# A change to a kernel

A Trainium2 kernel in raw Bass. Each change is traced through the code before it is run; then its result is given, and at the end why.

## The inputs

The reference program's inputs, by name, type and shape:

~~~text
x: float32 [32, 256, 512]
ctx_512: float32 [32, 256, 256]
L0_xattn_Wq: float32 [512, 512]
L0_xattn_bq: float32 [512]
L0_xattn_Wk: float32 [256, 512]
L0_xattn_bk: float32 [512]
L0_xattn_Wv: float32 [256, 512]
L0_xattn_bv: float32 [512]
L0_xattn_gamma: float32 [512]
L0_xattn_beta: float32 [512]
L1_xattn_Wq: float32 [512, 512]
L1_xattn_bq: float32 [512]
L1_xattn_Wk: float32 [256, 512]
L1_xattn_bk: float32 [512]
L1_xattn_Wv: float32 [256, 512]
L1_xattn_bv: float32 [512]
L1_xattn_Wo: float32 [512, 512]
L1_xattn_bo: float32 [512]
~~~

## The kernel

This version passes the check below. Parts that the changes do not touch are left out, as marked.

~~~python
from contextlib import ExitStack
import concourse.bass as bass
from concourse import mybir
F32 = mybir.dt.float32
F32R = mybir.dt.float32r
ALU = mybir.AluOpType
ACT = mybir.ActivationFunctionType
AX_X = mybir.AxisListType.X
P = 128
BANKS = 8
LOWEST = -3.4028235e38
EPS = 1e-6
FRONT = {"xT", "cT", "rb", "y", "s0", "rs", "wc", "pr"}
def tiles(name, n):
    return [(name, k) for k in range(n)]
STEADY = (tiles("xT", 4) + tiles("cT", 2) + tiles("y", 2) + tiles("nT", 4) + tiles("rb", 1) + tiles("s0", 2)
          + tiles("y1", 2) + [("wc", 0), ("rs", 0), ("wc", 1)] + tiles("s1", 2) + tiles("pr", 2) + tiles("pt", 2)
          + [("pr", 2), ("pc", 0), ("pr", 3), ("pc", 1)] + tiles("out", 4))
PREP0 = tiles("wqT0", 4) + tiles("wkT0", 2) + tiles("wqk0", 2) + tiles("u0", 1)
# ... lines 20 to 33 left out
BANK = place_banks()
def front_only(order):
    return [t for t in order if t[0] in FRONT]
def insert_after(order, tile, extra):
    at = order.index(tile) + 1
    return order[:at] + extra + order[at:]
FIRST = insert_after(insert_after(insert_after(front_only(STEADY), ("y", 1), PREP1A), ("s0", 1), PREP1B),
                     ("pr", 3), PREP1C)
FIRST = PREP0 + FIRST
LATE = (2, 3)
BANK["late", 2], BANK["late", 3] = 0, 1
BEFORE_LAST = [t for t in STEADY if t[0] != "out" or t[1] not in LATE]
LAST = insert_after([t for t in STEADY if t[0] not in FRONT], ("y1", 1), [("late", 2)])
LAST = insert_after(LAST, ("s1", 1), [("late", 3)])
class Iteration:
    def __init__(self, pairs, known, j=None):
        self.pairs, self.known, self.j = pairs, known, j
        self.front = j is not None or known < pairs
        self.back = j is not None or known > 0
        self.parity = known % 2
        self.before_last, self.last = j is None and known == pairs - 1, j is None and known == pairs
    def times(self, per, plus):
        return self.known * per + plus if self.j is None else self.j * (2 * per) + (self.known * per + plus)
# ... lines 57 to 62 stand in the diff
            return sum(1 for t in order[:end] if BANK[t] == b)
        if self.j is None and self.known == 0:
            return upto(FIRST, FIRST.index(tile) + 1)
        first, steady = upto(FIRST, len(FIRST)), upto(STEADY, len(STEADY))
        if self.last:
            before = first + (self.known - 2) * steady + upto(BEFORE_LAST, len(BEFORE_LAST))
            return before + upto(LAST, LAST.index(tile) + 1)
        return self.times(steady, first - steady + upto(STEADY, STEADY.index(tile) + 1))
def two_cross_attentions(nc, x, ctx, wq0, bq0, wk0, bk0, wv0, bv0, gamma, beta,
                         wq1, bq1, wk1, bk1, wv1, bv1, wo1, bo1, out):
    S, T, D = x.shape
    M, C = ctx.shape[1:]
    PAIRS = S // 2
    KD, KC = D // P, C // P
    J = 2 * T // P
    RT, RM = T // P, M // P
    SCALE = float(D) ** -0.5
    assert (T, M, D, C) == (256, 256, 512, 256) and wq0.shape == (D, D)
# ... lines 81 to 83 left out
    with ExitStack() as whole:
        def sb(name, shape, dt=F32, scope=whole):
            return scope.enter_context(nc.sbuf_tensor(name, shape, dt))
        def pair(name, shape, scope=whole):
            return sb(name + "_hi", shape, F32R, scope), sb(name + "_lo", shape, F32R, scope)
        def sem(name):
            return whole.enter_context(nc.semaphore(name))
        psum = [whole.enter_context(nc.psum_tensor(f"bank{b}", [P, 512], F32)) for b in range(BANKS)]
        ident = sb("ident", [P, P])
        ones_r = sb("ones_r", [P, P], F32R)
        WQK = [pair("wqk0", [P, KD, C]), pair("wqk1", [P, KD, C])]
        WV0 = pair("wv0", [P, KC, D])
        WVO = pair("wvo", [P, KC, D])
        terms = [sb("terms0", [P, KD + KC + 1]), sb("terms1", [P, KD + KC + 1])]
        ccol = [t[:, KD:KD + KC + 1] for t in terms]
        u_b = [sb("u0_b", [P, D]), sb("u1_b", [P, D])]
        bv0_b = sb("bv0_b", [P, D])
        gamma_b = sb("gamma_b", [P, D])
        beta_b = sb("beta_b", [P, D])
        gamma_col, bv1_col = sb("gamma_col", [P, KD]), sb("bv1_col", [P, KD])
# ... lines 104 to 109 stand in the diff
        N = sb("n", [P, J, D])
        rs = sb("rs", [P, J])
        prod = [sb("prod0", [P, D]), sb("prod1", [P, D])]
        bias2 = sb("bias2", [P, D])
        w_lo_sum = Y[1][:, 0, :]
        r0 = sb("r0", [P, J])
# ... lines 116 to 123 stand in the diff
        rstd = sb("rstd", [P, J])
        waited = sb("waited", [P, 2])
        minus_half = sb("minus_half", [P, J])
        CT_even, CN_even = pair("cT_even", [P, KC, J * P]), pair("cn_even", [P, J, C])
        with ExitStack() as stage0:
            wq0_sb = sb("wq0_sb", [P, KD, D], scope=stage0)
            wk0_sb = sb("wk0_sb", [P, KC, D], scope=stage0)
            wv0_sb = sb("wv0_sb", [P, KC, D], scope=stage0)
            wqT0 = sb("wqT0", [P, KD, D], scope=stage0)
            wkT0 = sb("wkT0", [P, KD, C], scope=stage0)
        CT_odd, CN_odd = pair("cT_odd", [P, KC, J * P]), pair("cn_odd", [P, J, C])
        W = pair("w", [P, 2, RM, T])
        WC = pair("wc", [P, 2, KC, T])
        CT, CN = [CT_even, CT_odd], [CN_even, CN_odd]
        with ExitStack() as stage1:
            wq1_sb = sb("wq1_sb", [P, KD, D], scope=stage1)
            wqT1 = sb("wqT1", [P, KD, D], scope=stage1)
            wk1_sb = sb("wk1_sb", [P, KC, D], scope=stage1)
            wkT1 = sb("wkT1", [P, KD, C], scope=stage1)
            wv1_sb = sb("wv1_sb", [P, KC, D], scope=stage1)
            wvT1 = sb("wvT1", [P, KD, C], scope=stage1)
            wo1_sb = sb("wo1_sb", [P, KD, D], scope=stage1)
            bo1_b = sb("bo1_b", [P, D], scope=stage1)
            bq0_b = sb("bq0_b", [P, D], scope=stage1)
            bk0_b = sb("bk0_b", [P, D], scope=stage1)
            bq1_b = sb("bq1_b", [P, D], scope=stage1)
            bk1_b = sb("bk1_b", [P, D], scope=stage1)
            betaq = sb("betaq", [P, KD], scope=stage1)
            dots = [sb(f"dots{n}", [P, KD + KC + 1], scope=stage1) for n in range(2)]
        NT = pair("nT", [P, KD, J * P])
        Y1 = pair("y1", [P, KC, J * P])
        PT = pair("pt", [P, 2, RM, T])
        PC = pair("pc", [P, 2, KC, T])
        E1 = sb("e1", [P, 2, RT, M])
        R = sb("r", [P, J, D])
        filled = [sem(f"filled{b}") for b in range(BANKS)]
        emptied = [sem(f"emptied{b}") for b in range(BANKS)]
        x_loaded = [sem("x_even_loaded"), sem("x_odd_loaded")]
        ctx_loaded = sem("ctx_loaded")
        last_stored = sem("last_stored")
        ROWS = 4
        rows_in_or_stored = sem("rows_in_or_stored")
        wq0_loaded = [sem(f"wq0_block{k}_loaded") for k in range(KD)]
        loaded = {n: sem(f"{n}_loaded") for n in
                  ("wk0", "wv0", "rows0", "rows1", "cols", "wq1", "wk1", "wv1", "wo1")}
        ident_ready, consts_ready, zeroed = sem("ident_ready"), sem("consts_ready"), sem("zeroed")
        wv0_hi, wv0_ready, gscale_ready = sem("wv0_rounded"), sem("wv0_ready"), sem("gscale_ready")
        dots_ready, u_ready, c_ready = sem("dots_ready"), sem("u_ready"), sem("c_ready")
        bvwo_ready, beta_added = sem("bvwo_ready"), sem("beta_added_to_bo")
        prep_hi = sem("prep_hi")
# ... lines 174 to 186 stand in the diff
            return psum[BANK[tile]]
        def wait_filled(eng, it, name, k=0):
            eng.wait_ge(filled[BANK[name, k]], it.fill((name, k)))
        def wait_emptied(eng, it, name, k=0):
            eng.wait_ge(emptied[BANK[name, k]], it.fill((name, k)))
        before_last = Iteration(PAIRS, PAIRS - 1)
        def residual_of(it):
            return XN[1 - before_last.parity] if it.last else R
        def run(eng, iteration):
            iteration(Iteration(PAIRS, 0))
            with eng.Fori(0, (PAIRS - 2) // 2) as j:
                iteration(Iteration(PAIRS, 1, j))
                iteration(Iteration(PAIRS, 2, j))
            iteration(Iteration(PAIRS, PAIRS - 1))
            iteration(Iteration(PAIRS, PAIRS))
        @block.sync
        def _(sp):
            def known_early(it, value):
                if it.j is not None:
# ... lines 206 to 213 left out
            sp.dma_start(wk0_sb[:], wk0.rearrange("(k p) e -> p k e", p=P)).then_inc(loaded["wk0"], 16)
            for t, v in ((bq0_b, bq0), (bk0_b, bk0)):
                sp.dma_start(t[:], v.partition_broadcast(P)).then_inc(loaded["rows0"], 16)
            sp.dma_start(XN[0][:], rows_of(x_rows, 0)).then_inc(x_loaded[0], 16)
            sp.dma_start(ctxn[:], rows_of(ctx_rows, 0)).then_inc(ctx_loaded, 16)
            sp.dma_start(wv0_sb[:], wv0.rearrange("(k p) e -> p k e", p=P)).then_inc(loaded["wv0"], 16)
            for t, v in ((bv0_b, bv0), (gamma_b, gamma), (beta_b, beta), (bo1_b, bo1)):
                sp.dma_start(t[:], v.partition_broadcast(P)).then_inc(rows_in_or_stored, 16)
            sp.dma_start(wq1_sb[:], wq1.rearrange("(k p) e -> p k e", p=P)).then_inc(loaded["wq1"], 16)
            for t, v in ((bq1_b, bq1), (bk1_b, bk1)):
                sp.dma_start(t[:], v.partition_broadcast(P)).then_inc(loaded["rows1"], 16)
            with nc.allow_non_contiguous_dma("two vectors, one element per partition"):
                for t, v in ((gamma_col, gamma), (bv1_col, bv1)):
                    sp.dma_start(t[:], by_partition(v)).then_inc(loaded["cols"], 16)
            sp.dma_start(wk1_sb[:], wk1.rearrange("(k p) e -> p k e", p=P)).then_inc(loaded["wk1"], 16)
# ... lines 229 to 236 stand in the diff
                if it.back and not it.last:
# ... lines 238 to 244 stand in the diff
                        .then_inc(x_loaded[1 - it.parity], 16)
                    sp.wait_ge(filled[BANK["cT", KC - 1]], cT_filled)
                    sp.wait_ge(cn_lo, cn_cut)
                    sp.dma_start(ctxn[:], rows_of(ctx_rows, upcoming)).then_inc(ctx_loaded, 16)
                if it.back and not it.before_last and not it.last:
                    for j in range(J):
                        sp.wait_ge(emptied[BANK["out", j]], out_made[j])
                    sp.dma_start(rows_of(out_rows, finished), R[:]).then_inc(rows_in_or_stored, 16)
                if it.last:
                    for j in range(J):
                        wait_emptied(sp, *((it, "late", j) if j in LATE else (before_last, "out", j)))
                    sp.dma_start(rows_of(out_rows, (PAIRS - 2) * J * P), R[:]).then_inc(rows_in_or_stored, 16)
                    for j in range(J):
                        wait_emptied(sp, it, "out", j)
                        start = ((PAIRS - 1) * J + j) * P
                        sp.dma_start(out_rows[start:start + P, :], residual_of(it)[:, j, :]).then_inc(last_stored, 16)
            run(sp, iteration)
            sp.wait_ge(rows_in_or_stored, 16 * (ROWS + PAIRS - 1))
            sp.wait_ge(last_stored, 16 * J)
        @block.tensor
        def _(pe):
            def begin(it, name, k=0):
                n = it.fill((name, k))
                if it.j is not None or n > 1:
                    pe.wait_ge(emptied[BANK[name, k]], n - 1)
                return at((name, k))
            def end(mm, name, k=0):
                mm.then_inc(filled[BANK[name, k]], 1)
# ... lines 273 to 306 left out
            def prepare0(it):
                pe.wait_ge(ident_ready, 2)
                for k in range(KD):
                    pe.wait_ge(wq0_loaded[k], 16)
                    for e in range(KD):
                        mm = pe.transpose(at(("wqT0", e))[:, k * P:(k + 1) * P], wq0_sb[:, k, e * P:(e + 1) * P],
# ... lines 313 to 318 left out
                spread(it, "u0", terms[0])
# ... lines 320 to 343 left out
            def transpose_inputs(it):
                xn = XN[it.parity]
                pe.wait_ge(x_loaded[it.parity], it.loads())
# ... lines 347 to 365 left out
            def spread_r0(it):
                pe.wait_ge(r0s_ready, it.times(1, 1))
                spread(it, "rb", r0s)
            def scores0(it):
                ct = CT[it.parity]
# ... lines 371 to 374 left out
                for b in range(2):
                    dst = begin(it, "s0", b)
                    for mt in range(RM):
                        m0 = b * M + mt * P
                        part = dst[:, mt * T:(mt + 1) * T]
                        terms = []
                        for c in range(KC):
                            terms += passes([h[:, c, m0:m0 + P] for h in ct],
                                            [h[:, c, b * T:(b + 1) * T] for h in Y])
                        mm = product(part, terms)
                    end(mm, "s0", b)
            def scores1(it):
                ct = CT[1 - it.parity]
                for c in range(KC):
                    wait_emptied(pe, it, "y1", c)
                for b in range(2):
                    dst = begin(it, "s1", b)
                    for tt in range(RT):
                        t0 = b * T + tt * P
# ... lines 394 to 398 left out
                    end(mm, "s1", b)
            def weigh(it, name, b, cn, probs):
                dst = begin(it, name, b)
                for ct in range(KC):
                    terms = []
                    for mt in range(RM):
                        terms += passes([h[:, b * RM + mt, ct * P:(ct + 1) * P] for h in cn],
                                        [h[:, b, mt, :] for h in probs])
                    mm = product(dst[:, ct * T:(ct + 1) * T], terms)
                end(mm, name, b)
            def weigh0(it, b):
                pe.wait_ge(w_lo, it.times(2 * RM, (b + 1) * RM))
                if b == 0:
                    pe.wait_ge(cn_lo, it.times(1, 1))
                weigh(it, "wc", b, CN[it.parity], W)
            def row_sums(it):
                pe.wait_ge(w_lo_added, it.times(1, 1))
                dst = begin(it, "rs")
                end(product(dst[:], [(ones_r[:], W[0][:, :, mt, :]) for mt in range(RM)] + [(ones_r[:], w_lo_sum)]),
                    "rs")
            def transpose_probs(it, b):
                wait_emptied(pe, it, "s1", b)
                transposes(it, "pt", b, [E1[:, b, tt, mt * P:(mt + 1) * P] for mt in range(RM) for tt in range(RT)])
            def apply(it, name, j, source, left, right):
                b, tt = divmod(j, RT)
# ... lines 424 to 430 left out
            def iteration(it):
                begin_it = it.j is None and it.known == 0
                if begin_it:
                    prepare0(it)
                if it.front:
                    transpose_inputs(it)
                    project(it, "y", "xT", WQK[0], XT)
                if begin_it:
                    prepare1a(it)
                if it.back:
                    transpose_n(it)
                if it.front:
                    spread_r0(it)
                    scores0(it)
                if begin_it:
                    prepare1b(it)
                if it.back:
# ... lines 448 to 450 left out
                if it.front:
# ... lines 452 to 454 left out
                if it.back:
# ... lines 456 to 458 left out
                if it.front:
                    if begin_it:
# ... lines 461 to 463 left out
                if it.back:
                    transpose_probs(it, 0)
                    transpose_probs(it, 1)
                for b in range(2):
                    if it.front:
                        apply(it, "pr", 2 + b, "wc", WC, WV0)
                    if it.back:
                        wait_emptied(pe, it, "pt", b)
                        weigh(it, "pc", b, CN[1 - it.parity], PT)
                if begin_it:
                    prepare1c(it)
                if it.back:
# ... lines 476 to 481 left out
        def _(act):
            def round_bank(it, name, k, dst, bias=None):
                wait_filled(act, it, name, k)
                if bias is not None:
                    i = act.activation(dst, at((name, k))[:], ACT.Identity, bias=bias)
                else:
                    i = act.activation(dst, at((name, k))[:], ACT.Copy)
                i.then_inc(hi[name] if name in hi else prep_hi, 1)
            def copy_bank(it, name, k, dst):
                wait_filled(act, it, name, k)
                act.activation(dst, at((name, k))[:], ACT.Copy).then_inc(emptied[BANK[name, k]], 1)
            def two(t, g):
                return t[:, 2 * g:2 * g + 2, :].rearrange("p k c -> p (k c)")
            def round_weights(it, L, k, scale):
                g, h = divmod(k, 2)
                wait_filled(act, it, f"wqk{L}", g)
                act.activation(WQK[L][0][:, k, :], at((f"wqk{L}", g))[:, h * C:(h + 1) * C], ACT.Copy,
                               scale=scale).then_inc(prep_hi, 1)
            def prepare0(it):
# ... lines 501 to 505 left out
                copy_bank(it, "u0", 0, u_b[0][:])
# ... lines 507 to 509 left out
                    copy_bank(it, "wqT1", e, wqT1[:, e, :])
                for g in range(2):
                    copy_bank(it, "wkT1", g, two(wkT1, g))
            def prepare1b(it):
                for g in range(2):
                    copy_bank(it, "wvT1", g, two(wvT1, g))
                act.wait_ge(gscale_ready, 1)
                for k in range(KD):
                    round_weights(it, 1, k, gscale[:, k:k + 1])
            def cut_v0(it):
                act.wait_ge(loaded["wv0"], 16)
                act.activation(WV0[0][:], wv0_sb[:], ACT.Copy).then_inc(wv0_hi, 1)
            def prepare1c(it):
                copy_bank(it, "u1", 0, u_b[1][:])
                act.wait_ge(c_ready, 2)
                for c in range(KC):
# ... lines 526 to 535 stand in the diff
                    act.wait_ge(rinv0_ready, it.times(2, b + 1))
                    for mt in range(RM):
                        q = b * RM + mt
                        act.activation(W[0][:, b, mt, :], E0[:, b, mt, :], ACT.Copy,
# ... lines 540 to 548 stand in the diff
            def bias_of_rows(it, j):
                wait_emptied(act, it, "rs")
                act.activation(bias[j], bv0_b[:], ACT.Copy, scale=rs[:, j:j + 1]).then_inc(bias_ready, 1)
            def row_terms(it, blocks):
                for j in blocks:
# ... lines 554 to 559 stand in the diff
                begin_it = it.j is None and it.known == 0
                if begin_it:
                    prepare0(it)
                if it.front:
                    for k in range(KD):
                        round_bank(it, "xT", k, XT[0][:, k, :])
                    for c in range(KC):
                        round_bank(it, "cT", c, CT[it.parity][0][:, c, :])
                    act.wait_ge(ctx_loaded, it.times(16, 16))
# ... lines 569 to 574 stand in the diff
                    prepare1a(it)
                if it.back:
                    for k in range(KD):
                        round_bank(it, "nT", k, NT[0][:, k, :])
# ... lines 579 to 591 stand in the diff
                    if begin_it:
                        act.wait_ge(rows_in_or_stored, 16 * ROWS)
                    for b in range(2):
                        round_bank(it, "wc", b, halves(WC[0], b))
                        bias_of_rows(it, b)
                    for j in range(2, J):
                        bias_of_rows(it, j)
                if it.back:
                    softmax1(it)
                if begin_it:
                    prepare1c(it)
                if it.back:
                    for b in range(2):
# ... lines 605 to 610 stand in the diff
            counted = {"prep": 0, "dots": 0}
            def low(it, name, k, dst, high, bias=None, per=0, back=0):
                dve.wait_ge(hi[name], it.times(per, k + 1 - back * per))
                src = at((name, k))[:]
                if bias is not None:
                    i = dve.scalar_tensor_tensor(dst, src, bias, high.bitcast(F32), ALU.add, ALU.subtract)
                else:
                    i = dve.tensor_tensor(dst, src, high.bitcast(F32), ALU.subtract)
                i.then_inc(emptied[BANK[name, k]], 1)
            def low_weights(it, name, k, parts, bank_parts, scales):
                counted["prep"] += len(parts)
                dve.wait_ge(prep_hi, counted["prep"])
                for (high, lo), src, scale in zip(parts, bank_parts, scales):
                    i = dve.scalar_tensor_tensor(lo, src, scale, high.bitcast(F32), ALU.mult, ALU.subtract)
                i.then_inc(emptied[BANK[name, k]], 1)
            def low_wqk(it, L, scale_of):
                for g in range(KD // 2):
                    bank = at((f"wqk{L}", g))
# ... lines 629 to 631 left out
            def dot(dst, a, b):
# ... lines 633 to 636 left out
                i = dve.tensor_tensor_reduce(N[:, n % J, :], a, b, 1.0, 0.0, ALU.mult, ALU.add, dst)
# ... lines 638 to 643 left out
            def wk_bq(L, wk, bq, bk):
# ... lines 645 to 648 left out
                dve.tensor_scalar(ccol[L], dots[L][:, KD:], SCALE, None, ALU.mult).then_inc(c_ready, 1)
            def prepare0(it):
                for e in (1, 3):
                    wait_filled(dve, it, "wqT0", e)
                    dve.tensor_copy(wqT0[:, e, :], at(("wqT0", e))[:]).then_inc(emptied[BANK["wqT0", e]], 1)
                wait_filled(dve, it, "wkT0", 1)
                dve.tensor_copy(wkT0[:, 2:4, :].rearrange("p k c -> p (k c)"), at(("wkT0", 1))[:])\
                   .then_inc(emptied[BANK["wkT0", 1]], 1)
# ... lines 657 to 663 left out
                dve.tensor_scalar(terms[0][:, :KD], dots[0][:, :KD], SCALE, None, ALU.mult).then_inc(u_ready, 1)
                low_wqk(it, 0, lambda k: SCALE)
            def prepare1a(it):
                dve.wait_ge(loaded["cols"], 16 * 2)
                dve.tensor_scalar(gscale[:], gamma_col[:], SCALE, None, ALU.mult).then_inc(gscale_ready, 1)
                dve.wait_ge(rows_in_or_stored, 16 * ROWS)
                dve.tensor_tensor(bo1_b[:], bo1_b[:], beta_b[:], ALU.add).then_inc(beta_added, 1)
            def cut_v0(it):
                dve.wait_ge(wv0_hi, 1)
                dve.tensor_tensor(WV0[1][:], wv0_sb[:], WV0[0][:].bitcast(F32), ALU.subtract).then_inc(wv0_ready, 1)
            def row_terms1(it):
# ... lines 675 to 679 left out
                dve.tensor_tensor(terms[1][:, :KD], dots[1][:, :KD], gscale[:], ALU.mult).then_inc(u_ready, 1)
                wait_filled(dve, it, "q1")
                dve.tensor_tensor(bq1_b[:], at(("q1", 0))[:], bq1_b[:], ALU.add).then_inc(emptied[BANK["q1", 0]], 1)
            def beta_wq1(it):
                dve.wait_ge(rows_in_or_stored, 16 * ROWS)
                for e in range(KD):
                    wait_emptied(dve, it, "wqT1", e)
                    dot(betaq[:, e:e + 1], wqT1[:, e, :], beta_b[:])
                dots_done()
            def prepare1b(it):
                low_wqk(it, 1, lambda k: gscale[:, k:k + 1])
            def column_terms1(it):
                wait_emptied(dve, it, "q1")
                dve.wait_ge(loaded["wk1"], 16)
                wk_bq(1, wk1_sb, bq1_b, bk1_b)
            def finish_beta(it):
                dve.wait_ge(beta_added, 1)
                wait_filled(dve, it, "bo1")
                dve.tensor_tensor(beta_b[:], at(("bo1", 0))[:], bo1_b[:], ALU.add)\
                   .then_inc(emptied[BANK["bo1", 0]], 1)
# ... lines 700 to 715 stand in the diff
                    if b == 0:
                        wait_emptied(dve, it, "rb")
                    wait_filled(dve, it, "s0", b)
                    dve.memset(waited[:, b:b + 1], 0.0)
# ... lines 720 to 746 stand in the diff
                    q = slice(b * RM, (b + 1) * RM)
                    dve.reciprocal(rinv0[:, q], sum0[:, q]).then_inc(rinv0_ready, 1)
                for b in range(2):
                    for mt in range(RM):
                        q = b * RM + mt
                        dve.wait_ge(hi["w"], it.times(2 * RM, q + 1))
                        dve.scalar_tensor_tensor(W[1][:, b, mt, :], E0[:, b, mt, :], rinv0[:, q:q + 1],
                                                 W[0][:, b, mt, :].bitcast(F32), ALU.mult, ALU.subtract)\
                           .then_inc(w_lo, 1)
            def output(it, j, name="out", pair_of=None):
                wait_filled(dve, it, name, j)
                dve.wait_ge(resid_ready, (pair_of or it).times(J, j + 1 - J))
                r = residual_of(pair_of or it)
                dve.scalar_tensor_tensor(r[:, j, :], at((name, j))[:], rinv1[:, j:j + 1], r[:, j, :],
                                         ALU.mult, ALU.add).then_inc(emptied[BANK[name, j]], 1)
            def norm_and_output(it):
                xn = XN[it.parity]
                def add(j):
                    wait_filled(dve, it, "pr", j)
                    dve.wait_ge(x_biased, it.times(J, j + 1))
                    dve.tensor_tensor(xn[:, j, :], at(("pr", j))[:], xn[:, j, :], ALU.add)\
                       .then_inc(emptied[BANK["pr", j]], 1)
# ... lines 769 to 771 left out
                def aggregate(b):
                    for j in range(b * RT, (b + 1) * RT):
                        dve.bn_aggr(mv[:, j, :], stats[:, j, :]).then_inc(mv_ready, 1)
                    dve.wait_ge(mv_ready, it.times(J, (b + 1) * RT))
                    q = slice(b * RT, (b + 1) * RT)
                    dve.tensor_scalar(var_eps[:, q], mv[:, q, 1], EPS, None, ALU.add).then_inc(var_ready, 1)
                def normalise(j):
                    dve.wait_ge(rstd_ready, it.times(2, j // RT + 1))
                    dve.tensor_scalar(N[:, j, :], xn[:, j, :], mv[:, j, 0:1], rstd[:, j:j + 1], ALU.subtract,
                                      ALU.mult).then_inc(n_ready, 1)
                def cut_pc(b):
                    low(it, "pc", b, halves(PC[1], b), halves(PC[0], b), per=2, back=1)
                def cut_pt(b):
                    low(it, "pt", b, halves(PT[1], b), halves(PT[0], b), per=2, back=1)
                if it.front:
                    add(0)
                    statistics(0)
                    add(1)
                if it.back:
                    cut_pt(0)
                    cut_pt(1)
                if it.front:
                    statistics(1)
                if it.back:
                    wait_emptied(dve, it, "s1", 1)
                    if it.last:
                        wait_emptied(dve, it, "late", 3)
                    dve.reciprocal(rinv1[:], sum1[:]).then_inc(rinv1_ready, 1)
                if it.front:
                    dve.wait_ge(stats_ready, it.times(J, RT))
                    add(2)
                    aggregate(0)
                    statistics(2)
                if it.back:
                    cut_pc(0)
                if it.front:
                    if it.back:
# ... lines 809 to 812 left out
                    add(3)
# ... lines 814 to 817 left out
                if it.back:
# ... lines 819 to 822 left out
                if it.back:
                    dve.wait_ge(rinv1_ready, it.times(1, 0))
                    output(it, 0)
                    if it.front and not it.before_last:
                        dve.wait_ge(stats_ready, it.times(J, J))
                    output(it, 1)
                if it.front and not it.before_last:
                    if not it.back:
                        dve.wait_ge(stats_ready, it.times(J, J))
                    aggregate(1)
                    if not it.back:
                        finish_beta(it)
                if it.back and not it.before_last:
                    output(it, 2)
                if it.front and not it.before_last:
                    normalise(2)
                    normalise(3)
                if it.back and not it.before_last:
                    output(it, 3)
            def halves(t, b):
                return t[:, b].rearrange("p k t -> p (k t)")
            def iteration(it):
                begin_it = it.j is None and it.known == 0
                if begin_it:
                    prepare0(it)
                if it.front:
                    for k in range(KD):
# ... lines 850 to 856 stand in the diff
                    prepare1a(it)
                    cut_v0(it)
                if it.back:
                    for k in range(KD):
                        low(it, "nT", k, NT[1][:, k, :], NT[0][:, k, :], per=KD, back=1)
                if it.front:
                    maxima0(it)
                if begin_it:
                    beta_wq1(it)
                if it.front:
                    normalise0(it)
                if begin_it:
                    row_terms1(it)
                if it.back:
                    for c in range(KC):
                        low(it, "y1", c, Y1[1][:, c, :], Y1[0][:, c, :], bias=ccol[1][:, c:c + 1], per=KC, back=1)
                if it.front:
                    wait_filled(dve, it, "rs")
                    for j in range(J):
                        q = slice(j * P, (j + 1) * P)
                        i = dve.tensor_tensor_reduce(halves(E0, 0)[:, q], at(("rs", 0))[:, q], ident[:], 1.0, 0.0,
                                                     ALU.mult, ALU.add, rs[:, j:j + 1])
                    i.then_inc(emptied[BANK["rs", 0]], 1)
                    for b in range(2):
                        low(it, "wc", b, halves(WC[1], b), halves(WC[0], b), per=2)
                if begin_it:
# ... lines 883 to 886 left out
                if it.back:
# ... lines 888 to 891 left out
                if begin_it:
# ... lines 893 to 895 left out
        def _(pool):
# ... lines 897 to 903 left out
            def cut_ctx(it):
                pool.wait_ge(hi["cn"], it.times(1, 1))
                pool.tensor_tensor(CN[it.parity][1][:], ctxn[:], CN[it.parity][0][:].bitcast(F32), ALU.subtract)\
                    .then_inc(cn_lo, 1)
            def bv_wo():
                pool.wait_ge(loaded["wo1"], 16)
                pool.wait_ge(loaded["cols"], 16 * 2)
                pool.wait_ge(u_ready, 2)
                pool.tensor_tensor(wq1_sb[:], wo1_sb[:], bv1_col[:].unsqueeze(2).to_broadcast([P, KD, D]), ALU.mult)\
                    .then_inc(bvwo_ready, 1)
                for half in (2, 1):
                    pool.wait_ge(bvwo_ready, 3 - half)
                    pool.tensor_tensor(wq1_sb[:, 0:half, :], wq1_sb[:, 0:half, :], wq1_sb[:, half:2 * half, :],
                                       ALU.add).then_inc(bvwo_ready, 1)
            def rstds(it):
                for b in range(2):
                    pool.wait_ge(var_ready, it.times(2, b + 1))
                    q = slice(b * RT, (b + 1) * RT)
                    pool.tensor_tensor(rstd[:, q], var_eps[:, q], minus_half[:, q], ALU.pow).then_inc(rstd_ready, 1)
            def row_products(it, blocks):
                for j in blocks:
                    pool.wait_ge(n_ready, it.times(J, j + 1 - J))
# ... lines 926 to 931 stand in the diff
                                   W[1][:, :, 1, :].bitcast(F32), ALU.add).then_inc(w_lo_added, 1)
            def add_bias(it):
                xn = XN[it.parity]
                for j in range(J):
                    pool.wait_ge(bias_ready, it.times(J, j + 1))
                    pool.tensor_tensor(xn[:, j, :], bias[j], xn[:, j, :], ALU.add).then_inc(x_biased, 1)
            def scale_n(it):
                if not it.last:
                    pool.wait_ge(rows_in_or_stored, it.times(16, 16 * (ROWS - 1)))
                r = residual_of(it)
                for j in range(J):
                    pool.wait_ge(n_ready, it.times(J, j + 1 - J))
                    pool.tensor_tensor(r[:, j, :], N[:, j, :], gamma_b[:], ALU.mult).then_inc(scaled_ready, 1)
            def add_beta(it, blocks):
                r = residual_of(it)
                for j in blocks:
# ... lines 948 to 962 stand in the diff
                    add_beta(it, (0, 1))
                if it.j is None and it.known == 0:
                    bv_wo()
                if it.front:
                    add_bias(it)
                if it.back:
                    add_beta(it, (2, 3))
                if it.front:
                    rstds(it)
            def guarded(it):
                if it.j is None and it.known == 0:
                    iteration(it)
                    wait_emptied(pool, it, "u1")
                    wait_emptied(pool, it, "bo1")
                else:
# ... lines 978 to 997 left out
~~~

## The check

Each version is built for the chip and then run in the instruction-level simulator with its race detector on. The run must end, and the outputs must be finite and agree with the reference within bounds. A version can fail by a data race, a semaphore race, a deadlock, NaN or inf, wrong values, a read of memory that it has not written, or a refusal by the build. The simulator fills memory that was never written with NaN and refuses most reads of bytes that still belong to an earlier tile.

## Change 1, to the kernel above

~~~diff
--- before.py
+++ after.py
@@ -57,6 +57,12 @@
     def loads(self):
         n = 16 * (self.known // 2 + 1)
         return n if self.j is None else self.j * 16 + n
+    def next_loads(self):
+        n = 16 * ((self.known + 1) // 2 + 1)
+        return n if self.j is None else self.j * 16 + n
+    @property
+    def more(self):
+        return self.j is not None or self.known < self.pairs - 1
     def fill(self, tile):
         b = BANK[tile]
         def upto(order, end):
@@ -104,6 +110,8 @@
         gscale = sb("gscale", [P, KD])
         XN = [sb("x_even", [P, J, D]), sb("x_odd", [P, J, D])]
         ctxn = sb("ctxn", [P, J, C])
+        with ExitStack() as between_projections:
+            xprod = sb("xprod", [P, J, D], scope=between_projections)
         XT = pair("xT", [P, KD, J * P])
         Y = pair("y", [P, KC, J * P])
         E0 = sb("e0", [P, 2, RM, T])
@@ -116,8 +124,8 @@
         r0s = sb("r0s", [P, J])
         RB = sb("rb", [P, J * P])
         bias = [prod[0][:], prod[1][:], bias2[:], RB[:]]
-        mx0, neg0, sum0, rinv0 = (sb(n, [P, J]) for n in ("mx0", "neg0", "sum0", "rinv0"))
-        r1, mx1, top1, neg1, sum1, rinv1 = (sb(n, [P, J]) for n in ("r1", "mx1", "top1", "neg1", "sum1", "rinv1"))
+        neg0, sum0, rinv0 = (sb(n, [P, J]) for n in ("neg0", "sum0", "rinv0"))
+        r1, r1s, negmx1, neg1, sum1, rinv1 = (sb(n, [P, J]) for n in ("r1", "r1s", "negmx1", "neg1", "sum1", "rinv1"))
         stats = sb("stats", [P, J, 6])
         mv = sb("mv", [P, J, 2])
         var_eps = sb("var_eps", [P, J])
@@ -174,13 +182,13 @@
         hi = {n: sem(f"{n}_hi_ready") for n in ("xT", "cT", "cn", "y", "w", "wc", "nT", "y1", "pt", "pc")}
         cn_lo, w_lo, w_lo_added = sem("cn_lo_ready"), sem("w_lo_ready"), sem("w_lo_added")
         r0_ready, r0s_ready, exp0_ready = sem("r0_ready"), sem("r0s_ready"), sem("exp0_ready")
-        mx0_ready, neg0_ready, rinv0_ready = sem("mx0_ready"), sem("neg0_ready"), sem("rinv0_ready")
+        xprod_ready, r1s_ready = sem("xprod_ready"), sem("r1s_ready")
+        neg0_ready, rinv0_ready = sem("neg0_ready"), sem("rinv0_ready")
         bias_ready, x_biased = sem("bias_ready"), sem("x_biased")
         stats_ready, mv_ready = sem("stats_ready"), sem("mv_ready")
         var_ready, rstd_ready, n_ready = sem("var_ready"), sem("rstd_ready"), sem("n_ready")
         prod_ready, r1_ready = sem("prod_ready"), sem("r1_ready")
-        mx1_ready, top1_ready, neg1_ready, rinv1_ready = (sem("mx1_ready"), sem("top1_ready"),
-                                                          sem("neg1_ready"), sem("rinv1_ready"))
+        negmx1_ready, neg1_ready, rinv1_ready = sem("negmx1_ready"), sem("neg1_ready"), sem("rinv1_ready")
         scaled_ready, resid_ready = sem("scaled_ready"), sem("resid_ready")
         block = whole.enter_context(nc.Block())
         def at(tile):
@@ -229,8 +237,7 @@
             sp.dma_start(wv1_sb[:], wv1.rearrange("(k p) e -> p k e", p=P)).then_inc(loaded["wv1"], 16)
             sp.dma_start(wo1_sb[:], wo1.rearrange("(k p) e -> p k e", p=P)).then_inc(loaded["wo1"], 16)
             def iteration(it):
-                more = it.j is not None or it.known < PAIRS - 1
-                if more:
+                if it.more:
                     upcoming = known_early(it, it.times(J * P, J * P))
                     cT_filled = known_early(it, it.fill(("cT", KC - 1)))
                     cn_cut = known_early(it, it.times(1, 1))
@@ -238,7 +245,7 @@
                     finished = known_early(it, it.times(J * P, -J * P))
                     n_made = known_early(it, it.times(J, 0))
                     out_made = [known_early(it, it.fill(("out", j))) for j in range(J)]
-                if more:
+                if it.more:
                     if it.back:
                         sp.wait_ge(n_ready, n_made)
                     sp.dma_start(XN[1 - it.parity][:], rows_of(x_rows, upcoming))\
@@ -526,10 +533,11 @@
                     round_bank(it, "wvo", c, WVO[0][:, c, :])
             def softmax0(it):
                 for b in range(2):
-                    act.wait_ge(neg0_ready, it.times(2, b + 1))
+                    wait_emptied(act, it, "s0", b)
                     for mt in range(RM):
                         q = b * RM + mt
-                        e = act.activation(E0[:, b, mt, :], E0[:, b, mt, :], ACT.Exp,
+                        act.wait_ge(neg0_ready, it.times(2 * RM, q + 1))
+                        e = act.activation(E0[:, b, mt, :], E0[:, b, mt, :], ACT.Exp, scale=-1.0,
                                            bias=neg0[:, q:q + 1], accum_out=sum0[:, q:q + 1])
                     e.then_inc(exp0_ready, 1)
                 for b in range(2):
@@ -540,9 +548,9 @@
                                        scale=rinv0[:, q:q + 1]).then_inc(hi["w"], 1)
             def softmax1(it):
                 for b in range(2):
-                    act.wait_ge(neg1_ready, it.times(2, b - 1))
                     for tt in range(RT):
                         q = b * RT + tt
+                        act.wait_ge(neg1_ready, it.times(J, q + 1 - J))
                         e = act.activation(E1[:, b, tt, :], at(("s1", b))[:, tt * M:(tt + 1) * M], ACT.Exp,
                                            bias=neg1[:, q:q + 1], accum_out=sum1[:, q:q + 1])
                     e.then_inc(emptied[BANK["s1", b]], 1)
@@ -554,6 +562,16 @@
                     act.wait_ge(prod_ready, it.times(J, j + 1 - J))
                     act.activation(prod[j % 2][:], prod[j % 2][:], ACT.Copy,
                                    accum_out=r1[:, j:j + 1]).then_inc(r1_ready, 1)
+            def shifted_row_terms(it):
+                act.wait_ge(r1_ready, it.times(J, 0))
+                act.activation(r1s[:], r1[:], ACT.Identity, bias=ccol[1][:, KC:KC + 1]).then_inc(r1s_ready, 1)
+            def next_row_terms0(it):
+                for j in range(J):
+                    act.wait_ge(xprod_ready, it.times(J, j + 1))
+                    act.activation(xprod[:, j, :], xprod[:, j, :], ACT.Copy,
+                                   accum_out=r0[:, j:j + 1]).then_inc(r0_ready, 1)
+                act.wait_ge(r0_ready, it.times(J, 2 * J))
+                act.activation(r0s[:], r0[:], ACT.Identity, bias=ccol[0][:, KC:KC + 1]).then_inc(r0s_ready, 1)
             def halves(t, b):
                 return t[:, b].rearrange("p k t -> p (k t)")
             def iteration(it):
@@ -569,6 +587,9 @@
                     act.activation(CN[it.parity][0][:], ctxn[:], ACT.Copy).then_inc(hi["cn"], 1)
                     if begin_it:
                         cut_v0(it)
+                if it.back:
+                    row_terms(it, (0, 1))
+                if it.front:
                     for c in range(KC):
                         round_bank(it, "y", c, Y[0][:, c, :], bias=ccol[0][:, c:c + 1])
                 if begin_it:
@@ -579,13 +600,13 @@
                 if it.front:
                     copy_bank(it, "rb", 0, RB[:])
                 if it.back:
-                    row_terms(it, (0, 1))
+                    row_terms(it, (2, 3))
+                    shifted_row_terms(it)
                 if it.front:
                     softmax0(it)
                 if begin_it:
                     prepare1b(it)
                 if it.back:
-                    row_terms(it, (2, 3))
                     for c in range(KC):
                         round_bank(it, "y1", c, Y1[0][:, c, :], bias=ccol[1][:, c:c + 1])
                 if it.front:
@@ -605,6 +626,8 @@
                         round_bank(it, "pt", b, halves(PT[0], b))
                     for b in range(2):
                         round_bank(it, "pc", b, halves(PC[0], b))
+                if it.more:
+                    next_row_terms0(it)
             run(act, iteration)
         @block.vector
         def _(dve):
@@ -700,16 +723,15 @@
             def prepare1c(it):
                 for c in range(KC):
                     low_weights(it, "wvo", c, [[h[:, c, :] for h in WVO]], [at(("wvo", c))[:]], [1.0])
-            def row_terms0(it):
-                dve.wait_ge(x_loaded[it.parity], it.loads())
-                if it.j is None and it.known == 0:
-                    wait_emptied(dve, it, "u0")
+            def first_row_terms0():
+                dve.wait_ge(x_loaded[0], 16)
+                wait_emptied(dve, Iteration(PAIRS, 0), "u0")
                 for j in range(J):
-                    if it.j is not None or it.known or j:
-                        dve.wait_ge(r0_ready, it.times(J, j))
-                    dve.tensor_tensor_reduce(RB[:], XN[it.parity][:, j, :], u_b[0][:], 1.0, 0.0, ALU.mult,
+                    if j:
+                        dve.wait_ge(r0_ready, j)
+                    dve.tensor_tensor_reduce(RB[:], XN[0][:, j, :], u_b[0][:], 1.0, 0.0, ALU.mult,
                                              ALU.add, r0[:, j:j + 1]).then_inc(r0_ready, 1)
-                dve.wait_ge(r0_ready, it.times(J, J))
+                dve.wait_ge(r0_ready, J)
                 dve.tensor_scalar(r0s[:], r0[:], ccol[0][:, KC:KC + 1], None, ALU.add).then_inc(r0s_ready, 1)
             def maxima0(it):
                 for b in range(2):
@@ -720,27 +742,20 @@
                     for mt in range(RM):
                         q = b * RM + mt
                         i = dve.tensor_tensor_reduce(E0[:, b, mt, :], at(("s0", b))[:, mt * T:(mt + 1) * T],
-                                                     RB[:, b * T:(b + 1) * T], 1.0, LOWEST, ALU.add, ALU.max,
-                                                     mx0[:, q:q + 1])
-                        i.then_inc(*((emptied[BANK["s0", b]], 1) if mt == RM - 1 else (mx0_ready, 1)))
-                    dve.wait_ge(mx0_ready, it.times(2, b + 1))
-                    wait_emptied(dve, it, "s0", b)
-                    q = slice(b * RM, (b + 1) * RM)
-                    dve.tensor_scalar(neg0[:, q], mx0[:, q], -1.0, None, ALU.mult).then_inc(neg0_ready, 1)
+                                                     RB[:, b * T:(b + 1) * T], -1.0, -LOWEST, ALU.add, ALU.min,
+                                                     neg0[:, q:q + 1])
+                        i.then_inc(neg0_ready, 1)
             def maxima1(it):
-                s = ccol[1][:, KC:KC + 1]
-                dve.wait_ge(r1_ready, it.times(J, 0))
+                dve.wait_ge(r1s_ready, it.times(1, 0))
                 for b in range(2):
                     wait_filled(dve, it, "s1", b)
                     q = slice(b * RT, (b + 1) * RT)
-                    dve.tensor_reduce(mx1[:, q], at(("s1", b))[:].rearrange("p (t m) -> p t m", t=RT), AX_X,
-                                      ALU.max).then_inc(mx1_ready, 1)
-                    dve.wait_ge(mx1_ready, it.times(2, b - 1))
-                    dve.scalar_tensor_tensor(top1[:, q], r1[:, q], s, mx1[:, q], ALU.add, ALU.add)\
-                       .then_inc(top1_ready, 1)
-                    dve.wait_ge(top1_ready, it.times(2, b - 1))
-                    dve.scalar_tensor_tensor(neg1[:, q], r1[:, q], s, top1[:, q], ALU.add, ALU.subtract)\
-                       .then_inc(neg1_ready, 1)
+                    dve.tensor_reduce(negmx1[:, q], at(("s1", b))[:].rearrange("p (t m) -> p t m", t=RT), AX_X,
+                                      ALU.max, negate=True).then_inc(negmx1_ready, 1)
+                    dve.wait_ge(negmx1_ready, it.times(2, b - 1))
+                    for q in range(b * RT, (b + 1) * RT):
+                        dve.tensor_scalar(neg1[:, q:q + 1], negmx1[:, q:q + 1], r1s[:, q:q + 1], r1s[:, q:q + 1],
+                                          ALU.subtract, ALU.add).then_inc(neg1_ready, 1)
             def normalise0(it):
                 for b in range(2):
                     dve.wait_ge(exp0_ready, it.times(2, b + 1))
@@ -850,7 +865,8 @@
                         low(it, "xT", k, XT[1][:, k, :], XT[0][:, k, :], per=KD)
                     for c in range(KC):
                         low(it, "cT", c, CT[it.parity][1][:, c, :], CT[it.parity][0][:, c, :], per=KC)
-                    row_terms0(it)
+                    if begin_it:
+                        first_row_terms0()
                     for c in range(KC):
                         low(it, "y", c, Y[1][:, c, :], Y[0][:, c, :], bias=ccol[0][:, c:c + 1], per=KC)
                 if begin_it:
@@ -926,6 +942,14 @@
                     if j >= 2:
                         pool.wait_ge(r1_ready, it.times(J, j - 1 - J))
                     pool.tensor_tensor(prod[j % 2][:], N[:, j, :], u_b[1][:], ALU.mult).then_inc(prod_ready, 1)
+            def next_column_products(it):
+                if it.j is None and it.known == 0:
+                    wait_emptied(pool, it, "u0")
+                wait_filled(pool, it, "y", KC - 1)
+                pool.wait_ge(x_loaded[1 - it.parity], it.next_loads())
+                for j in range(J):
+                    pool.tensor_tensor(xprod[:, j, :], XN[1 - it.parity][:, j, :], u_b[0][:], ALU.mult)\
+                        .then_inc(xprod_ready, 1)
             def add_w_lo(it):
                 pool.wait_ge(w_lo, it.times(2 * RM, 2 * RM))
                 pool.tensor_tensor(w_lo_sum.rearrange("p (b t) -> p b t", b=2), W[1][:, :, 0, :].bitcast(F32),
@@ -948,15 +972,15 @@
                     pool.wait_ge(scaled_ready, it.times(J, j + 1 - J))
                     pool.tensor_tensor(r[:, j, :], r[:, j, :], beta_b[:], ALU.add).then_inc(resid_ready, 1)
             def iteration(it):
+                if it.back:
+                    row_products(it, (0, 1))
                 if it.front:
                     cut_ctx(it)
                 if it.back:
-                    row_products(it, (0, 1))
-                    if it.front:
-                        scale_n(it)
                     row_products(it, (2, 3))
-                    if not it.front:
-                        scale_n(it)
+                    scale_n(it)
+                if it.more:
+                    next_column_products(it)
                 if it.front:
                     add_w_lo(it)
                 if it.back:
~~~

### Trace

1. The hunks, in order.
- `Iteration`: adds `next_loads()` and `more`.
- New SBUF tensor `xprod` [P, J, D], freed at once, allocated just before `XT`.
- `mx0`, `mx1`, `top1` go; `r1s`, `negmx1` come; semaphores `xprod_ready`, `r1s_ready`, `negmx1_ready` come; `mx0_ready`, `mx1_ready`, `top1_ready` go.
- Sync: `more` becomes `it.more`.
- `softmax0`: waits `wait_emptied(act, it, "s0", b)`, then `neg0_ready` per block; `scale=-1.0`.
- `softmax1`: waits `neg1_ready` per block.
- Act: new `shifted_row_terms` (`r1s`) and `next_row_terms0` (`xprod`, `r0`, `r0s`); `row_terms` calls move earlier.
- Dve: `row_terms0` becomes `first_row_terms0`, first trip only.
- `maxima0`: negated scores, min into `neg0`, every instruction increments `neg0_ready`; the increment of `emptied[BANK["s0", b]]` is removed.
- `maxima1`: `negate=True`, `neg1` per column.
- Pool: new `next_column_products`; `row_products` and `scale_n` reordered.

2. Constants. T = M = 256, D = 512, C = 256 give KD = 4, KC = 2, J = 4, RT = RM = 2.

3. How the bank semaphores count. `fill(tile)` is the number of tiles placed in that bank up to and including the tile. `begin` waits `emptied >= n - 1` before refilling. `end` increments `filled` once per tile. `wait_emptied` waits `emptied[bank] >= fill(tile)`. Every tile therefore needs exactly one increment of `emptied`.

4. Who empties `("s0", b)` before the change? In `maxima0`: `i.then_inc(*((emptied[BANK["s0", b]], 1) if mt == RM - 1 else (mx0_ready, 1)))`. The block mt = 1 incremented `emptied`, and dve then ran `wait_emptied(dve, it, "s0", b)`. With that line present the count closed, so it was the one increment for this tile.

5. Who empties it after the change? The replacement is `i.then_inc(neg0_ready, 1)` for both mt. The rest of `maxima0` holds `dve.memset(waited[:, b:b + 1], 0.0)` with no increment; this line is context and unchanged. The exp instructions in `softmax0` read `E0`, not PSUM, and end in `e.then_inc(exp0_ready, 1)`. The pool hunks increment `xprod_ready` only. No added line increments `emptied` for an s0 tile. An unchanged line that did so would have counted twice in the passing version.

6. First trip, b = 0. Let n = `fill(("s0", 0))` in `FIRST`.
- The n − 1 earlier tiles of that bank each give one increment, so `emptied` reaches n − 1. PE fills s0 and `filled` reaches n.
- Dve passes `wait_filled(dve, it, "s0", 0)`, runs both `tensor_tensor_reduce`, and raises `neg0_ready` to 2; after b = 1 it stands at 4.
- Act enters `softmax0` and waits `emptied >= n`. The value is n − 1.

7. Can a later tile of the same bank supply the missing increment? An emptier acts only after its tile is filled, and `begin` for tile n + 1 waits `emptied >= n`, the same unreachable value. The `prepare0` transposes write through `at(("wqT0", e))` directly, but they come earlier. The helpers `transposes` and `spread` are left out. Position in the streams settles it regardless. After `scores0` PE goes to `prepare1b`, whose wvT1 banks are emptied by act's `copy_bank` in `prepare1b(it)`, which stands after `softmax0(it)`. On dve the next blocks are `beta_wq1` and `normalise0`, and the latter starts with `dve.wait_ge(exp0_ready, it.times(2, b + 1))` = 1, which needs the stalled exp. `beta_wq1` holds waits and `dot` calls into `betaq`. All dve emptiers after s0 (among them `low_wqk(it, 1, ...)`, "q1", "rs", "wc") lie behind `normalise0`. Act, dve, then PE at `w_lo` and pool at `add_w_lo` all stop: a hang on the first trip, whatever the schedule.

8. Is there an earlier failure at the build?
- Space: `xprod` is 4 × 512 × 4 = 8192 bytes per partition, freed before `XT`, whose hi tensor is 4 × 512 × 4 = 8192 bytes. It lies over `XT[0]` if the allocator reuses the freed bytes; the peak does not grow then.
- Operands: the pool product uses SBUF only. `tensor_tensor_reduce` has one PSUM input, the limit the Trainium skill, PSUM — Partial Sum Buffer, sets for a VectorE instruction. The new `tensor_scalar` takes two fp32 pointer scalars of one dtype on the same partitions. On `negate=True` and on an fp32 tensor aliasing an F32R matmul operand the Trainium skill does not say; no printed line shows a refusal.

9. Is there a race before the stall? `next_column_products` on trip 0 runs before `add_w_lo`, so it does execute.
- It writes `xprod` over `XT[0]`. Readers of `XT[0]` are the "y" matmuls and dve's `low(it, "xT", ...)`. `wait_filled(pool, it, "y", KC - 1)` follows the last y matmul. Matmuls complete in program order (the Trainium skill, TensorE: Matmul & The Clock Gate), so the first y tile is done too. `project` is left out; it needs the low halves, and its arguments name "xT" as the source whose emptying follows those dve reads.
- It reads `XN[1]` after `x_loaded[1] >= next_loads()` = 16 × (1 // 2 + 1) = 16, the load sync issues in trip 0. It reads `u_b[0]` after `wait_emptied(pool, it, "u0")`. Both reads are ordered.
- `first_row_terms0` keeps the old trip-0 values: waits 16, j, and 4. `RB` is written before `r0s_ready`, which gates the "rb" fill and act's copy.

10. The remaining counts, briefly.
- `neg0_ready`: 4 per trip; wait 4·known + q + 1, which is 1..4 on trip 0.
- `next_loads`: known = 1, j = 0 gives 32 on `x_loaded[0]`, the second even load; known = 2 gives 32 on `x_loaded[1]`. These agree with `loads()` of the following trip.
- `xprod_ready`: 4 per trip with `more`; wait 4·known + j + 1.
- `r0_ready`: 4 from dve, then 4 per act call; wait 4·known + 8 is 8 on trip 0. `r0s_ready` reaches known + 2 after trip known, which PE's `times(1, 1)` needs on the next trip.
- `neg1_ready`: 4 per back trip; wait 4·known + q − 3 is 1..4 at known = 1. `r1s_ready` waits known; `r1_ready` waits 4·known.
- Values: E0 = −(s + rb), `neg0` = min = −max, exp(−E0 + neg0) = exp(s + rb − max), the same softmax. `neg1` = (−max − r1s) + r1s = −max up to rounding.
These counts close, and most of them are never reached.

11. Weighing. The removed increment of `emptied[BANK["s0", b]]` leaves act's new `wait_emptied(act, it, "s0", 0)` unsatisfiable on trip 0, and PE's next use of that bank blocks on the same count even without that wait. This is certain on every schedule. The only new accesses that run earlier, pool's writes to `xprod` over `XT[0]`, are ordered by `wait_filled(pool, it, "y", KC - 1)`. The forecast is a deadlock at the first `softmax0`.

Verdict before the run: it deadlocks (chance of passing: 2 in 100).

### Result

The version deadlocked.

~~~text
DeadlockException: Deadlock detected!
simulate(): machine quiescent with 20 timeline(s) still parked — deadlock:
  core 0 I-1715: parked on SemWait { wait: SyncWait { sync_type: semaphore, id: 112, ant_name: Some("emptied4"), wait_mode: sem_ge_imm, wait_value: Some(4), wait_reg: None }, receive_overhead_ns: 4 }
  core 0 I-2251: parked on SemWait { wait: SyncWait { sync_type: semaphore, id: 161, ant_name: Some("exp0_ready"), wait_mode: sem_ge_imm, wait_value: Some(1), wait_reg: None }, receive_overhead_ns: 7 }
  core 0 I-2885: parked on SemWait { wait: SyncWait { sync_type: semaphore, id: 157, ant_name: Some("w_lo_ready"), wait_mode: sem_ge_imm, wait_value: Some(4), wait_reg: None }, receive_overhead_ns: 35 }
  core 0 I-3158: parked on SemWait { wait: SyncWait { sync_type: semaphore, id: 172, ant_name: Some("n_ready"), wait_mode: sem_ge_reg, wait_value: None, wait_reg: Some("SP_tmp_97") }, receive_overhead_ns: 0 }
[cut]
~~~

## Trying a fix

Steps 4 to 7 found this fault: `emptied4` parked at 4 is act's `wait_emptied(act, it, "s0", 0)`; `exp0_ready` at 1 is dve, `w_lo_ready` at 4 pool, `n_ready` sync. Block mt = 1 must increment `emptied` again, so act must count one `neg0_ready` per b.

~~~diff
--- before.py
+++ after.py
@@ -535,7 +535,7 @@
                 for b in range(2):
                     wait_emptied(act, it, "s0", b)
+                    act.wait_ge(neg0_ready, it.times(2, b + 1))
                     for mt in range(RM):
                         q = b * RM + mt
-                        act.wait_ge(neg0_ready, it.times(2 * RM, q + 1))
                         e = act.activation(E0[:, b, mt, :], E0[:, b, mt, :], ACT.Exp, scale=-1.0,
                                            bias=neg0[:, q:q + 1], accum_out=sum0[:, q:q + 1])
@@ -745,5 +745,5 @@
                                                      RB[:, b * T:(b + 1) * T], -1.0, -LOWEST, ALU.add, ALU.min,
                                                      neg0[:, q:q + 1])
-                        i.then_inc(neg0_ready, 1)
+                        i.then_inc(*((emptied[BANK["s0", b]], 1) if mt == RM - 1 else (neg0_ready, 1)))
             def maxima1(it):
                 dve.wait_ge(r1s_ready, it.times(1, 0))
~~~

Each s0 tile again gets one increment of `emptied`, from its last reader. Act waits for it, which covers block mt = 1, and for `neg0_ready` at 2·known + b + 1, which covers mt = 0, before either exp. A later increment on that bank follows a refill that waits for this one. The remaining risk is a second fault behind the stall: `xprod` over `XT[0]`, the negated reductions, or the new `r0` counts. The trace found these closed, so a pass is likely. Chance of passing: 87 in 100.

The patched version passed the check.

The pass confirms that the missing `emptied` increment was the whole failure in this check, and that the new counts close; the patched version was not run on a chip. The fault is cured. "`emptied4` parked at 4 is act's" is only likely, since the bank table is left out and a later `begin` on that bank would wait for the same value. The patch gives up the change's one `neg0_ready` per block. It keeps the change's early `wait_emptied`, so the exp of block mt = 0 still waits for the reduce of mt = 1.

## Why change 1 failed

The rule comes from the code: each PSUM tile needs one increment of its bank's `emptied` semaphore, since `wait_emptied` waits for `it.fill((name, k))` and `begin` for `n - 1`. Before the change, `maxima0` gave it for each "s0" tile with `(emptied[BANK["s0", b]], 1) if mt == RM - 1`, and that let both waits be met.

A chip would hang too (not run): no instruction that can still run raises the semaphore to the value waited for, and the Trainium skill, Debugging Trainium Hangs, names unsatisfiable semaphore waits as a cause of hangs.

The trace in hindsight. Steps 4 to 6 decided it and hold. The message fits step 7's chain through VectorE and GpSimd. No printed line of it can be tied to TensorE, so step 7's stop of TensorE at `w_lo` is not confirmed; with `place_banks` and TensorE's `prepare1b` left out, it may stop earlier in `begin`. Step 7 also leaned on the left-out parts of `dot`; step 9 guessed the left-out `project` from its arguments. Step 11 is wrong to call the writes to `xprod` the only new accesses before the stall: GpSimd's reads of `XN[1]` and `u_b[0]`, which step 9 lists, and VectorE's writes to `neg0` also come before it.

The runs settle step 8: the build accepted `negate=True` and `xprod`. The patched version leaves `xprod` and the other counts of step 10 unchanged and passes in the simulator, with `neg0_ready` at 2 a trip instead of 4.

To carry over. When a change rewrites a `then_inc` that chose between two semaphores, list every increment that goes and every wait counted on it. Where PSUM banks are counted by `filled` and `emptied`, each tile must keep exactly one increment of `emptied`.
